# Rescheduling of the h2 weight sums and copies, the last flag check and the first product-weight loads in the decoder's FFN phase

A Trainium2 kernel in raw Bass, reviewed for correctness before it was run.

## The reference

~~~python
import numpy as np
import jax
import jax.numpy as jnp
def _softmax(x, axis=-1):
    return jax.nn.softmax(x, axis=axis)
def _gelu(x):
    return jax.nn.gelu(x, approximate=True)
def _silu(x):
    return jax.nn.silu(x)
def _sigmoid(x):
    return jax.nn.sigmoid(x)
def _layernorm(x, axis=-1, eps=1e-05):
    m = jnp.mean(x, axis=axis, keepdims=True)
    v = jnp.var(x, axis=axis, keepdims=True)
    return (x - m) / jnp.sqrt(v + eps)
def _scatter_add(tgt, idx, src, axis=0):
    return tgt.at[idx].add(src)
def _segment_sum(src, seg, n):
    return jax.ops.segment_sum(src, seg, n)
kernel_name = 'mk_decoder_preln_d1_seqx_r4_41ae4d'
def setup_inputs(seed: int=0):
    np.random.seed(seed)
    _w = jnp.asarray
    def _rec_inputs():
        import jax
        import jax.numpy as jnp
        _rk = jax.random.key(seed)
        x = -0.0003929 + 0.9999 * jax.random.normal(jax.random.fold_in(_rk, 1), (8, 512, 256), jnp.float32)
        _lenS = 512 - jax.random.randint(jax.random.fold_in(_rk, 7), (8,), 0, max(1, 512 // 4) + 1, jnp.int32)
        _lenS2 = 64 - jax.random.randint(jax.random.fold_in(_rk, 8), (8,), 0, max(1, 64 // 4) + 1, jnp.int32)
        _ctx_1024P = jax.random.normal(jax.random.fold_in(_rk, 11), (8, 16, 256), jnp.float32)
        _ctx_1024c = jax.random.dirichlet(jax.random.fold_in(_rk, 511), 0.3 * jnp.ones((16,), jnp.float32), (8, 64))
        _ctx_1024t = jnp.einsum('bsk,bkd->bsd', _ctx_1024c, _ctx_1024P)
        _ctx_1024t = _ctx_1024t * jax.lax.rsqrt(jnp.mean(jnp.square(_ctx_1024t)) + 1e-12) * 0.953939
        ctx_1024 = 2.81802e-05 + 1.00001 * (_ctx_1024t + 0.3 * jax.random.normal(jax.random.fold_in(_rk, 611), (8, 64, 256), jnp.float32))
        _validS = jnp.arange(512)[None, :] < _lenS[:, None]
        _validS2 = jnp.arange(64)[None, :] < _lenS2[:, None]
        _causal = jnp.tril(jnp.ones((512, 512), dtype=bool))
        mask_SxS2_ik1 = jnp.where(jnp.broadcast_to(_validS2[0:1, :], (512, 64)), 1, 0).astype(jnp.int32)
        return (x, ctx_1024, mask_SxS2_ik1)
    x, ctx_1024, mask_SxS2_ik1 = _rec_inputs()
    def _L0_attn_setup():
        import jax, jax.numpy as jnp
        import numpy as np
        import math
        B, T, C = (4, 512, 256)
        H, DQK, DV = (16, 64, 64)
        key = jax.random.key(seed)
        k1, k2, k3, k4, k5 = jax.random.split(key, 5)
        x_q = jax.random.normal(k1, (B, T, C), dtype=jnp.float32)
        w_q = jax.random.normal(k2, (H, DQK, C), dtype=jnp.float32) / math.sqrt(C)
        w_k = jax.random.normal(k3, (H, DQK, C), dtype=jnp.float32) / math.sqrt(C)
        w_v = jax.random.normal(k4, (H, DV, C), dtype=jnp.float32) / math.sqrt(C)
        w_o = jax.random.normal(k5, (DV * H, C), dtype=jnp.float32) / math.sqrt(C)
        return {'x_q': x_q, 'w_q': w_q, 'w_k': w_k, 'w_v': w_v, 'w_o': w_o}
    _L0_attn_all = _L0_attn_setup()
    _L0_attn_in = {k: v for k, v in _L0_attn_all.items() if k in ('w_q', 'w_k', 'w_v', 'w_o')}
    del _L0_attn_all
    def _L0_xattn_setup():
        import jax, jax.numpy as jnp
        import numpy as np
        B, N, M, D_MODEL, D_K, D_V = (8, 512, 512, 256, 256, 256)
        NEG = -1000000000.0
        key = jax.random.key(seed)
        ks = jax.random.split(key, 10)
        s = 1.0 / np.sqrt(D_MODEL)
        return {'querys': jax.random.normal(ks[0], (B, N, D_MODEL), jnp.float32), 'keys': jax.random.normal(ks[1], (B, M, D_MODEL), jnp.float32), 'values': jax.random.normal(ks[2], (B, M, D_MODEL), jnp.float32), 'mask': jax.random.randint(ks[3], (N, M), 0, 2, jnp.int32), 'Wq': jax.random.normal(ks[4], (D_K, D_MODEL), jnp.float32) * s, 'bq': jnp.zeros((D_K,), jnp.float32), 'Wk': jax.random.normal(ks[5], (D_K, D_MODEL), jnp.float32) * s, 'bk': jnp.zeros((D_K,), jnp.float32), 'Wv': jax.random.normal(ks[6], (D_V, D_MODEL), jnp.float32) * s, 'bv': jnp.zeros((D_V,), jnp.float32)}
    _L0_xattn_all = _L0_xattn_setup()
    _L0_xattn_in = {k: v for k, v in _L0_xattn_all.items() if k in ('Wq', 'bq', 'Wk', 'bk', 'Wv', 'bv')}
    del _L0_xattn_all
    def _L0_ffn_setup():
        import jax, jax.numpy as jnp
        import numpy as np
        D_IN, D_HID = (256, 1024)
        def _ternary(key, shape):
            return jax.random.randint(key, shape, -1, 2).astype(jnp.float32)
        def _tlin(x, w, s):
            return jnp.einsum('bsi,oi->bso', x, w) * s
        key = jax.random.key(seed)
        ks = jax.random.split(key, 12)
        inv = lambda fan: 1.0 / np.sqrt(fan).astype(np.float32)
        return {'x': jax.random.normal(ks[0], (4, 512, D_IN), dtype=jnp.float32), 'w1_w': _ternary(ks[1], (D_HID, D_IN)), 'w1_s': jax.random.uniform(ks[2], (D_HID,), dtype=jnp.float32) * inv(D_IN), 'w2_w': _ternary(ks[3], (D_HID, D_IN)), 'w2_s': jax.random.uniform(ks[4], (D_HID,), dtype=jnp.float32) * inv(D_IN), 'h1_w': _ternary(ks[5], (D_HID, D_HID)), 'h1_s': jax.random.uniform(ks[6], (D_HID,), dtype=jnp.float32) * inv(D_HID), 'h2_w': _ternary(ks[7], (D_HID, D_HID)), 'h2_s': jax.random.uniform(ks[8], (D_HID,), dtype=jnp.float32) * inv(D_HID), 'w3_w': _ternary(ks[9], (D_IN, D_HID)), 'w3_s': jax.random.uniform(ks[10], (D_IN,), dtype=jnp.float32) * inv(D_HID)}
    _L0_ffn_all = _L0_ffn_setup()
    _L0_ffn_in = {k: v for k, v in _L0_ffn_all.items() if k in ('w1_w', 'w1_s', 'w2_w', 'w2_s', 'h1_w', 'h1_s', 'h2_w', 'h2_s', 'w3_w', 'w3_s')}
    del _L0_ffn_all
    return {'x': x, 'ctx_1024': ctx_1024, 'mask_SxS2_ik1': mask_SxS2_ik1, 'L0_attn_w_q': _L0_attn_in['w_q'], 'L0_attn_w_k': _L0_attn_in['w_k'], 'L0_attn_w_v': _L0_attn_in['w_v'], 'L0_attn_w_o': _L0_attn_in['w_o'], 'L0_xattn_Wq': _L0_xattn_in['Wq'], 'L0_xattn_bq': _L0_xattn_in['bq'], 'L0_xattn_Wk': _L0_xattn_in['Wk'], 'L0_xattn_bk': _L0_xattn_in['bk'], 'L0_xattn_Wv': _L0_xattn_in['Wv'], 'L0_xattn_bv': _L0_xattn_in['bv'], 'L0_ffn_w1_w': _L0_ffn_in['w1_w'], 'L0_ffn_w1_s': _L0_ffn_in['w1_s'], 'L0_ffn_w2_w': _L0_ffn_in['w2_w'], 'L0_ffn_w2_s': _L0_ffn_in['w2_s'], 'L0_ffn_h1_w': _L0_ffn_in['h1_w'], 'L0_ffn_h1_s': _L0_ffn_in['h1_s'], 'L0_ffn_h2_w': _L0_ffn_in['h2_w'], 'L0_ffn_h2_s': _L0_ffn_in['h2_s'], 'L0_ffn_w3_w': _L0_ffn_in['w3_w'], 'L0_ffn_w3_s': _L0_ffn_in['w3_s']}
def reference(x, ctx_1024, mask_SxS2_ik1, L0_attn_w_q, L0_attn_w_k, L0_attn_w_v, L0_attn_w_o, L0_xattn_Wq, L0_xattn_bq, L0_xattn_Wk, L0_xattn_bk, L0_xattn_Wv, L0_xattn_bv, L0_ffn_w1_w, L0_ffn_w1_s, L0_ffn_w2_w, L0_ffn_w2_s, L0_ffn_h1_w, L0_ffn_h1_s, L0_ffn_h2_w, L0_ffn_h2_s, L0_ffn_w3_w, L0_ffn_w3_s):
    import jax
    import jax.numpy as jnp
    def _L0_attn_ref(x_q, w_q, w_k, w_v, w_o):
        import jax, jax.numpy as jnp
        import numpy as np
        import math
        B, T, C = (4, 512, 256)
        H, DQK, DV = (16, 64, 64)
        q = jnp.einsum('ntc,hdc->nhtd', x_q, w_q)
        k = jnp.einsum('ntc,hdc->nhtd', x_q, w_k)
        v = jnp.einsum('ntc,hdc->nhtd', x_q, w_v)
        a = jnp.einsum('nhtd,nhsd->nhts', q, k) / math.sqrt(q.shape[3])
        t = a.shape[2]
        causal_forbidden = jnp.arange(t)[:, None] < jnp.arange(t)[None, :]
        a = jnp.where(causal_forbidden[None, None], -jnp.inf, a)
        a = jax.nn.softmax(a, axis=3)
        y = jnp.einsum('nhts,nhsd->nthd', a, v).reshape(a.shape[0], t, -1)
        return y @ w_o
    def _L0_xattn_ref(querys, keys, values, mask, Wq, bq, Wk, bk, Wv, bv):
        import jax, jax.numpy as jnp
        import numpy as np
        B, N, M, D_MODEL, D_K, D_V = (8, 512, 512, 256, 256, 256)
        NEG = -1000000000.0
        q = querys @ Wq.T + bq
        k = keys @ Wk.T + bk
        v = values @ Wv.T + bv
        scores = jnp.einsum('bnd,bmd->bnm', q, k)
        scores = jnp.where(mask[None, :, :] == 0, NEG, scores)
        weights = jax.nn.softmax(scores, axis=2)
        out = jnp.einsum('bnm,bmd->bnd', weights, v)
        return out
    def _L0_ffn_ref(x, w1_w, w1_s, w2_w, w2_s, h1_w, h1_s, h2_w, h2_s, w3_w, w3_s):
        import jax, jax.numpy as jnp
        import numpy as np
        D_IN, D_HID = (256, 1024)
        def _ternary(key, shape):
            return jax.random.randint(key, shape, -1, 2).astype(jnp.float32)
        def _tlin(x, w, s):
            return jnp.einsum('bsi,oi->bso', x, w) * s
        h = jax.nn.silu(_tlin(x, w1_w, w1_s)) * _tlin(x, w2_w, w2_s)
        h = jax.nn.gelu(_tlin(h, h1_w, h1_s), approximate=False)
        h = jax.nn.gelu(_tlin(h, h2_w, h2_s), approximate=False)
        return _tlin(h, w3_w, w3_s)
    x = x + _L0_attn_ref(_layernorm(x, axis=-1), L0_attn_w_q, L0_attn_w_k, L0_attn_w_v, L0_attn_w_o)
    x = x + _L0_xattn_ref(_layernorm(x, axis=-1), ctx_1024, ctx_1024, mask_SxS2_ik1, L0_xattn_Wq, L0_xattn_bq, L0_xattn_Wk, L0_xattn_bk, L0_xattn_Wv, L0_xattn_bv)
    x = x + _L0_ffn_ref(_layernorm(x, axis=-1), L0_ffn_w1_w, L0_ffn_w1_s, L0_ffn_w2_w, L0_ffn_w2_s, L0_ffn_h1_w, L0_ffn_h1_s, L0_ffn_h2_w, L0_ffn_h2_s, L0_ffn_w3_w, L0_ffn_w3_s)
    return x
_drawn_inputs = setup_inputs
def setup_inputs(seed=0):
    import zlib
    import numpy as np
    out = dict(_drawn_inputs(seed))
    spreads = {'L0_xattn_bq': (0.0, 0.1), 'L0_xattn_bk': (0.0, 0.1), 'L0_xattn_bv': (0.0, 0.1)}
    factors = {}
    for name, (base, spread) in spreads.items():
        noise = np.random.default_rng([zlib.crc32(name.encode()), seed]).standard_normal(out[name].shape)
        drawn = base * np.exp(spread * noise) if base else spread * noise
        out[name] = jnp.asarray(drawn.astype(out[name].dtype))
    for name, factor in factors.items():
        out[name] = (out[name] * factor).astype(out[name].dtype)
    return out
~~~

## The kernel before

This version passed the check below.

Parts that the change does not touch are left out, as marked.

~~~python
import concourse.bass as bass
from concourse import mybir
from contextlib import ExitStack
B, T, C, H = 8, 512, 256, 16
NT = 4
NEG = -1e30
EPS = 1e-5
NG, NP = B * H, B * H // 2
FIRST_BYTE = 16512
class Waits:
    def __init__(self, e):
        self.e, self.at = e, {}
    def wait_ge(self, sem, n):
        if n > self.at.get(sem.name, 0):
            self.at[sem.name] = n
            self.e.wait_ge(sem, n)
HEAD = {
    "PE": """
        idle.0 rows.0.0 rows.0.1 idle.1 v.0 k.0 q.0 k.1 v.1 v.2 S.0.3 S.0.2 S.0.1 q.1 v.3 S.1.3 S.1.2 k.2 T.0.2
        v.4 T.0.1 T.0.0 S.1.1 q.2 k.3 AV.0.0 AV.0.1 S.2.3 T.1.2 S.2.2 q.3 T.1.1 S.2.1 T.1.0 k.4 q.4 v.5 S.3.3
        S.3.2 AV.1.0 AV.1.1 T.2.0 T.2.2 v.6 v.7 T.2.1 S.3.1 AV.2.0 S.4.3 AV.2.1 O.1 T.3.2 S.4.2 T.3.0 S.4.1
        T.3.1 k.5 q.5 AV.3.0 AV.3.1 O.2 S.5.3 S.5.2 T.4.2 T.4.0 k.6 rows.1.0 T.4.1 S.5.1 AV.4.0 rows.1.1 q.6
# ... lines 23 to 53 left out
BATCH = {
# ... lines 55 to 100 left out
TAIL = {
    "PE": """
# ... lines 103 to 109 left out
        S.63.3 S.63.2 xv.0 xv.1 xf.0 xf.1 T.62.1 S.63.1 T.62.0 xc xs.0 AV.62.0 O.61 AV.62.1 T.63.0 T.63.2 xpt.0
        T.63.1 O.62 xo.0.0 xo.0.1 AV.63.0 AV.63.1 xv.2 xv.3 xt.0.1.0 xt.0.1.1 ft.2 O.63 O.64 g.0.0 u.0.0 g.0.1
        u.0.1 g.0.2 u.0.2 g.0.3 u.0.3 g.0.4 u.0.4 g.0.5 u.0.5 g.0.6 u.0.6 g.0.7 u.0.7 ft.3""",
    "ACT": """
        yo.52.0 e.53.1.0 e.53.0.1 yo.52.1 e.53.0.0 vh.56 ph.53.2.0 ph.53.2.1 e.54.3.0 kh.55 e.54.2.0 vh.57
# ... lines 115 to 134 left out
    "DVE": """
# ... lines 136 to 149 left out
        m.61.0.1 m.61.0.0 pl.60.2.1 pl.60.2.0 ys.59.1 kl.62 pl.60.0.1 pl.60.0.0 pl.60.1.0 pl.60.1.1 r.61.2
        xtl.0.0.0 ql.62 ys.60.0 r.61.0 ys.60.1 xtl.0.0.1 os.59 pl.61.2.1 pl.61.2.0 m.62.3.0 m.62.2.1 m.62.3.1
        m.62.2.0 fl.0 pl.61.0.0 m.62.0.0 os.60 fl.1 pl.61.1.1 m.62.1.0 pl.61.0.1 kl.63 r.62.2 m.62.1.1 fl.2
        ql.63 m.62.0.1 ys.61.0 fl.3 xka.0 pl.61.1.0 bql xkl.0 r.62.0 xka.1 fl.4 ys.61.1 xkl.1 pl.62.2.0 m.63.2.0
        m.63.2.1 m.63.3.1 pl.62.2.1 xva.0 xva.1 m.63.3.0 xfl.0 fl.5 r.63.2 xfl.1 m.63.1.0 pl.62.1.0 m.63.1.1
        pl.62.0.0 pl.62.1.1 m.63.0.0 pl.62.0.1 m.63.0.1 fl.6 xvl.0 r.63.0 xs1.0 xs2.0 xs3.0 xs4.0 os.61 ys.62.0
        xvl.1 xr.0 ys.62.1 pl.63.0.0 pl.63.2.1 xpl.0 pl.63.0.1 pl.63.1.0 pl.63.1.1 xoa.0.0 os.62 fl.7 pl.63.2.0
        xoa.0.1 lsum.0.1 ys.63.0 fl.8 xva.2 ys.63.1 lnorm.0.1 xva.3 flag.2 fl.9 xtl.0.1.0 xtl.0.1.1 fl.10 fm.2
        fl.11 xvl.2 xvl.3 os.63 os.64 hm.0.0 hm.0.1 hl.0.0 hm.0.2 hl.0.1 hm.0.3 hl.0.2 hl.0.3 hm.0.4 fl.12
        hl.0.4 hm.0.5 lsum.1.0 flag.3 hl.0.5 fm.3 hm.0.6 hm.0.7 lnorm.1.0 hl.0.6 hl.0.7 fl.13 fl.14 fl.15 fl.16""",
    "POOL": """
        yl.51 n.53.3.1 n.53.2.0 n.53.3.0 n.53.2.1 lpow.0.0 yh.52 n.53.1.1 n.53.1.0 n.53.0.1 yl.52 n.53.0.0
        n.54.3.0 n.54.2.1 n.54.3.1 n.54.2.0 n.54.0.0 n.54.1.1 n.54.0.1 n.54.1.0 yh.53 yl.53 n.55.3.1 n.55.2.1
        n.55.3.0 n.55.0.1 n.55.1.0 n.55.1.1 n.55.0.0 yh.54 yl.54 n.55.2.0 n.56.2.1 n.56.3.1 n.56.3.0 n.56.2.0
        n.56.1.1 n.56.0.0 n.56.0.1 n.56.1.0 yh.55 yl.55 n.57.2.1 n.57.2.0 n.57.3.0 n.57.3.1 n.57.1.0 n.57.0.0
        n.57.0.1 yh.56 yl.56 n.57.1.1 n.58.3.0 n.58.2.0 n.58.3.1 n.58.2.1 n.58.0.0 n.58.1.0 yh.57 yl.57 n.58.0.1
        n.58.1.1 n.59.3.0 n.59.2.0 n.59.2.1 n.59.0.1 n.59.3.1 n.59.1.0 n.59.0.0 yh.58 yl.58 n.59.1.1 n.60.2.1
        n.60.3.0 n.60.2.0 n.60.3.1 n.60.0.0 n.60.1.1 n.60.0.1 n.60.1.0 yh.59 yl.59 n.61.3.1 n.61.2.0 n.61.2.1
        n.61.3.0 n.61.0.0 n.61.0.1 n.61.1.1 n.61.1.0 yh.60 yl.60 n.62.2.1 n.62.3.0 n.62.2.0 n.62.3.1 n.62.0.1
        n.62.1.0 n.62.0.0 n.62.1.1 yh.61 yl.61 n.63.2.1 pz n.63.3.1 n.63.3.0 n.63.2.0 n.63.1.1 n.63.0.1 n.63.0.0
        n.63.1.0 yh.62 yl.62 lpow.0.1 yh.63 yl.63 hh.0.0 hh.0.2 hh.0.4 lpow.1.0""",
    "SP": """
        xload.0 st.6 mb ld.0 ld.1 ld.2 ld.3 ld.6 ld.5 ld.4 ld.7 ld.8 ld.9 ld.10 ld.11 ld.13 ld.14 st.7 ld.12
        ld.15 xload.1 ld.16""",
}
def steps(text):
    return [(k, *map(int, a)) for k, *a in (t.split(".") for t in text.split())]
def batch(engine, c):
    out = []
    for t in BATCH[engine].split():
        kind, lag, *a = t.split(":")
        if kind in ("ls", "lc", "rs", "ln0", "ln2", "tt2", "rows", "rows_high", "rows_low"):
            n, end = c + int(lag), B
        else:
            n, end = 8 * c + 6 + int(lag), NP + (kind in ("O", "os"))
        if n < end:
            out.append((kind, n, *map(int, a)))
    return out
BY_BLOCK = 2
SUM_H = {3: "sumld", 5: "sums", 6: "sumst", 7: "sumlook"}
def later():
    ln = ("lsum", "lpow", "lnorm")
    def xs(b):
        return [(f"xs{k}", b) for k in range(1, 5)] + [("xe", b), ("xr", b)]
    def xt(b, which):
        return [(k, b, which, j) for k in ("xt", "xth", "xtl")[b >= BY_BLOCK:] for j in range(2)]
    def norm(b, which):
        return [(k, b, which) for k in ln] + [("tv" if which else "tt", b)] * (b >= BY_BLOCK)
    def xpt(b):
        return [("xpt", b), ("xph", b), ("xpl", b)]
    def xo(b):
        return [(k, b, tt) for k in ("xo", "xoa") for tt in range(2)] + [("xst", b)] + norm(b, 1)
    def also(b, at):
        n = b + 1
        out = []
        if n < B:
            first = 1 if b == 0 else 0
            if at == (("h", 0) if b == 0 else ("w", 7)):
                out += xt(n, 0)
            if at == ("h", first):
                out += [("xs", n), ("xsc", n), ("xd", n), ("xsr", n)]
            if at == ("h", 0):
                out.append(("xload2", n))
            if at == ("h", first + 1):
                out += xs(n)
            if at == ("h", first + 2):
                out += xpt(n)
            if at == ("h", first + 3):
                out += xo(n)
            if at == ("h", 6):
                out += xt(n, 1)
        if at == ("h", 7) and b + 2 < B:
            out += norm(b + 2, 0) + [("td", b + 2)]
            if b + 3 < B:
                out.append(("xload", b + 3))
        return out
    o = [("s3",), ("xload", 2)]
    o.insert(0, ("xst", 0))
    look = 0
    for b in range(B):
        if b == B - 1:
            o.append(("flag", 1))
        if b:
            for m in range(8):
                o += [(k, b, m) for k in ("g", "u", "silu", "hm")]
                if b == B - 1 and m == 2:
                    o += [("ft", 1), ("fm", 1)]
                if m:
                    o += [("hh", b, m - 1), ("hl", b, m - 1)]
                if b == B - 1 and m in (3, 5):
                    o.append(("w3", m // 2 - 1))
                if (b, m) == (1, 0):
                    o.append(("sumcp",))
                if b < 7 and m in (2, 5):
                    o.append(("sumld" if m == 2 else "sums", b))
                if b == B - 1 and m == 5:
                    o += [("src", 0, "11"), ("wld", 0)]
            o += [("hh", b, 7), ("hl", b, 7)] + also(b, ("w", 7))
        if b == B - 1:
            loads = [("src", 0, "21"), ("wld", 1), ("src", 0, "12"), ("src", 0, "22")] + [("wld", i) for i in range(2, 6)]
        for m in range(8):
            if (b, m) == (0, 0):
                o += [("h", 0, 0)] + also(0, ("h", 0)) + [("gelu", 0, 0), ("hst", 0, 0), ("big", 15)]
            elif (b, m) == (0, 1):
                o += [("h", 0, 1)] + also(0, ("h", 1)) + [("gelu", 0, 1), ("hst", 0, 1), ("big", 16)]
            elif (b, m) == (0, 3):
                o += [("h", 0, 3), ("ft", 0), ("fm", 0), ("gelu", 0, 3), ("hst", 0, 3)] + also(0, ("h", 3))
            else:
                o += [(k, b, m) for k in ("h", "gelu", "hst")] + also(b, ("h", m))
            if b == 0 and m == 2:
                o.append(("flag", 0))
            if 0 < b < 6 and m < 2:
                o.append(("look", 2 * b - 2 + m))
            if (0 < b < 6 and m == 0) or (b < 5 and m == 2):
                o.append(("lookld", look))
                look += 1
            if 1 <= b < 7 and m in (0, 5):
                o.append(("sumst" if m == 0 else "sumlook", b))
            if b in (0, 6) and m in SUM_H:
                o.append((SUM_H[m], b and 7))
            if b == B - 1:
                o.append(loads[m])
                if 1 < m < 6:
                    o += [(k, 0, 0, m - 2) for k in ("oh", "ol")]
                if m == 6:
                    o += [("tsum", 0, j, k) for j in range(3) for k in range(4)]
    o.append(("use", 1))
    o.append(("wld", 6))
    for p in range(B // 2):
        o += pair(p)
    return o
PRODUCTS = 7
QUARTER = {1: 0, 4: 1, 5: 2, 6: 3}
def pair(p):
    o = []
    last = p == B // 2 - 1
    def after(i, m):
        if i == 0:
            return [("s1", p, m)]
        if i == 1:
            return [("c11", p, m)]
        return [(("u2", "u3", "c21", "c22", "c12")[i - 2], p, m)]
    def split(q, m):
        return [("ge", p, q, m)] * (q > 0) + [("Gh", p, q, m), ("Gl", p, q, m)]
    for i in range(PRODUCTS):
        new = (p, i + 1) if i < PRODUCTS - 1 else (p + 1, 0)
        for m in range(4):
            o.append(("prod", p, i, m))
            if new[0] < B // 2:
                o += [("oh", *new, m), ("ol", *new, m)]
            if m:
                o += after(i, m - 1)
            if m > 1 and i in QUARTER:
                o += split(QUARTER[i], m - 2)
        o += after(i, 3)
        if i in QUARTER:
            o += split(QUARTER[i], 2) + split(QUARTER[i], 3)
        if i == 0:
            if p:
                o += [("go", p - 1, 3), ("of", 2 * p - 1), ("xg", 2 * p + 1)]
            o += [("tsum", p, 3, k) for k in range(4)]
        if i == 2:
            o.append(("go", p, 0))
            if p == 0:
                o += [("xg", 0), ("xg", 1)]
        if 2 <= i <= 5 and not last:
            o.append(("src", p + 1, ("11", "12", "22", "21")[i - 2]))
        if i == 5:
            if not last:
                o += [("tsum", p + 1, j, k) for j in range(3) for k in range(4)]
            o += [("go", p, 1), ("of", 2 * p)]
            if not last:
                o.append(("xg", 2 * p + 2))
    o.append(("go", p, 2))
    if last:
        o += [("go", p, 3), ("of", 2 * p + 1)]
    return o
LOOP = range(6)
ORDER = {engine: steps(HEAD[engine]) + [i for c in LOOP for i in batch(engine, c)] + steps(TAIL[engine])
# ... lines 329 to 331 left out
def counted(engine, *kinds):
    seq = [i for i in ORDER[engine] if i[0] in kinds]
    return {i[1:] if len(kinds) == 1 else i: n + 1 for n, i in enumerate(seq)}
def program(nc, A, out):
    RMAX = bass.bass_isa.ReduceOp.max
    f32, f32r, i32 = mybir.dt.float32, mybir.dt.float32r, mybir.dt.int32
    ACT, ALU, AX = mybir.ActivationFunctionType, mybir.AluOpType, mybir.AxisListType
    root = ExitStack()
    x1_d = nc.dram_tensor("x1_scratch", (B, T, C), f32, kind="Internal").ap()
    x2_d = nc.dram_tensor("x2_scratch", (B, T, C), f32, kind="Internal").ap()
    xt_d = nc.dram_tensor("xt_scratch", (B, 4, 128, 256), f32, kind="Internal").ap()
    xa_d = nc.dram_tensor("xa_scratch", (B, 4, 128, 256), f32, kind="Internal").ap()
    ws_d = nc.dram_tensor("ws_scratch", (7, 128, 2048), f32, kind="Internal").ap()
    h_d = nc.dram_tensor("h_scratch", (B, 8, 128, T), f32, kind="Internal").ap()
# ... lines 346 to 349 left out
    def sem(name):
        return root.enter_context(nc.semaphore(name))
    def at(kb, name, shape, dt=f32):
        return nc.alloc_sbuf_tensor_at(name, shape, dt, offset=FIRST_BYTE + round(1024 * kb))
    psum = [root.enter_context(nc.psum_tensor(f"bank{i}", [128, 512], f32)) for i in range(8)]
# ... lines 355 to 364 left out
    L = 1.65625
    Wq = at(L, "Wq", [128, 2, 2, 1024], f32r)
    Wk = at(L + 16, "Wk", [128, 2, 2, 1024], f32r)
    Wv = at(L + 32, "Wv", [128, 2, 2, 1024], f32r)
    Vb = [at(L + k, f"V{i}", [128, NT, 4, 256], f32r) for i, k in enumerate((48, 148))]
    XTb = [at(L + 64 + 8 * i, f"XT{i}", [128, 2, 2, 512], f32r) for i in range(2)]
    xn = at(L + 80, "xn", [128, NT, 256])
    xb = [at(L + k, f"x{i}", [128, NT, 256]) for i, k in enumerate((88, 202, 84))]
    Kb = [at(L + k, f"K{i}", [128, 2, 512], f32r) for i, k in enumerate((92, 100))]
    Qb = [at(L + k, f"Q{i}", [128, 2, 512], f32r) for i, k in enumerate((96, 104))]
    Pb = [at(L + 108 + 10 * i, f"P{i}", [128, 2, 1280]) for i in range(2)]
    PT = at(L + 128, "PT", [128, 2, 2, 1280], f32r)
# ... lines 377 to 398 left out
    qf = [at(L + 88 + 2 * i, f"qf{i}", [128, 512]) for i in range(2)]
    xs = [at(L + k, f"xs{i}", [128, NT, 256]) for i, k in enumerate((84, 118))]
    xns = at(L + 80, "xns0", [128, NT, 256])
    vT = at(L + 100, "vT", [128, 4, 2, 256], f32r)
# ... lines 403 to 410 left out
    go = at(L + 122, "go", [128, 1024])
    hw = [at(L + k, f"hw{m}", [128, 2, 1024], f32r) for m, k in enumerate((148, 156, 128, 136, 164, 172, 180, 188))]
    Hb = [at(L + k, f"Hb{m}", [128, 2, 512], f32r) for m, k in enumerate((32, 36, 40, 48, 52, 56, 60, 144))]
    gt = [at(L + k, f"gt{i}", [128, 512]) for i, k in enumerate((46, 126, 196))]
    kbias = at(L + 200, "kbias", [128, 512])
    stC = at(L + 202, "stageC", [128, 1024])
    opb = [at(L + k, f"op{i}", [128, 4, 2, 512], f32r) for i, k in enumerate((0, 172))]
    srcb = [at(L + k, f"src{i}", [128, 4, 512]) for i, k in enumerate((64, 16, 24, 72, 80))]
    wset = [at(L + k, f"ws{i}", [128, 4, 4, 128], f32r) for i, k in enumerate((108, 198, 148, 156, 128, 136, 164))]
    sA = at(L + 188, "sA", [128, 4, 512])
    uB = at(L + 48, "uB", [128, 4, 512])
    G = [at(L + k, f"G{i}", [128, 2, 512], f32r) for i, k in enumerate((32, 36, 40, 44, 56, 60, 144, 122))]
    Gf = [at(L + k + 2, f"Gf{i}", [128, 512]) for i, k in enumerate((32, 36, 40, 44, 56, 60, 144, 122))]
    xg = [at(L + k, f"xg{i}", [128, NT, 256]) for i, k in enumerate((118, 88))]
    fout = [at(L + k, f"ft{i}", [128, 512]) for i, k in enumerate((126, 196))]
    s_const = sem("s_const")
    s_cld = [sem(f"s_cld{k}") for k in range(5)]
# ... lines 428 to 443 left out
    flat = lambda w, i: w[:, i, :, :].rearrange("p k f -> p (k f)")
    own = (slice(0, 64), slice(64, 128))
    OFF = {0: 0, 1: 512, 3: 896, 2: 1024}
    POFF = {3: 0, 2: 512, 1: 896, 0: 1152}
    S_COLS = {3: (0, 512), 2: (0, 384), 1: (0, 256), 0: (256, 384)}
# ... lines 449 to 453 left out
    for name, W, scale, c, a, b, k in (
# ... lines 455 to 460 left out
        t = stage[k].rearrange("p (k f) -> p k f", k=2) if c is None else stage[k][:, 0:b - a]
        apieces.append((src, part(W, 0, c, a, b), part(W, 1, c, a, b), scale, t, k))
    for c in range(2):
        cs = slice(c * 1024, c * 1024 + 1024)
        apieces.append((A["wo"][:, cs], flat(Wo, 0)[:, cs], flat(Wo, 1)[:, cs], 1.0, stage[5 + c], 5 + c))
    again = {7: 3, 8: 5, 9: 6}
    K_W, Q_W, V_W, O_W = (1, 5), (2, 7), (3, 8), 10
    STAGED = {(0, 0): 2, (0, 1): 3, (1, 0): 8, (1, 1): 5}
    banks, earlier = {}, {}
    user, turn = [None] * 8, 0
    for item in ORDER["PE"]:
        if item[0] == "prod":
            use = (item[3],)
        elif item[0] == "go" and item[2] in (0, 2):
            use = (4, 5) if item[2] == 0 else (6, 7)
        elif item[0] in ("S", "T"):
            use, turn = (turn % 8, (turn + 1) % 8), turn + 2
        elif item[0] in ("rows", "k", "q", "v", "AV", "O", "xk", "xf", "xc", "xv", "xs", "xsr", "xpt", "xt", "xo", "ft", "g", "u", "h"):
            use, turn = (turn % 8,), turn + 1
        else:
            continue
        banks[item] = [psum[k] for k in use]
        earlier[item] = [user[k] for k in use if user[k] is not None]
        for j, k in enumerate(use):
            user[k] = (item, j)
    bank = {item: b[0] for item, b in banks.items()}
    def read_done(item, j):
# ... lines 488 to 509 left out
        if kind == "xv":
            return s_xvf, n + 1
        if kind == "xs" and n:
            return s_xsc, n
        if kind in ("xs", "xsr"):
# ... lines 515 to 523 left out
        if kind == "u":
            return s_h, 8 * n + a[1] + 1
        if kind == "ft":
            return s_flag, FLAGS.index(n) + 1
        if kind == "h":
# ... lines 529 to 564 left out
    def pe_attention(e, w):
# ... lines 566 to 583 left out
        def project(P, kind):
            b, fs = P // 8, slice(P % 8 * 128, P % 8 * 128 + 128)
            W, X = (Wk if kind == "k" else Wq), XTb[b % 2]
            out, = claim(w, (kind, P))
# ... lines 588 to 592 left out
        def values(n):
            Hf, t = divmod(n, 4)
            b, hh = divmod(Hf, 2)
            X = XTb[b % 2]
            out, = claim(w, ("v", n))
            ts, fs = slice(t * 128, t * 128 + 128), slice(hh * 512, hh * 512 + 512)
            w.wait_ge(s_alo, V_W[hh])
            w.wait_ge(s_xlo, xT_done(b))
# ... lines 601 to 603 left out
        def scores(P, i0):
            Q, K = Qb[P % 2], Kb[P % 2]
            out = claim(w, ("S", P, i0))
            w.wait_ge(s_qklo, 2 * P + 2)
            for i in ((1, 0) if i0 == 1 else (i0,)):
                qs, at = slice(i * 128, i * 128 + 128), slice(*S_COLS[i])
                for k, (x, y) in enumerate(((0, 0), (0, 1), (1, 0))):
                    for a in range(2):
                        m = e.matmul(out[a][:, at], Q[own[a], x, qs], K[own[a], y, 0:128 * (i + 1)], start=k == 0,
# ... lines 613 to 625 left out
        def weighted(P, a):
            V = Vb[P // 4 % 2]
# ... lines 628 to 639 left out
        def out_product(L):
# ... lines 641 to 644 left out
            for t in (2 * tt, 2 * tt + 1):
                o, ts = out[:, t % 2 * 256:t % 2 * 256 + 256], slice(t * 128, t * 128 + 128)
                for i in range(2):
                    P = 2 * Qr + i
                    Y = Yb[P % 4]
# ... lines 650 to 690 left out
    def dve_attention(e, w):
# ... lines 692 to 759 left out
        def row_max(P, i, a):
# ... lines 761 to 765 left out
            else:
                w.wait_ge(s_const, 5)
                w.wait_ge(s_alo, STAGED[P, a])
            e.tensor_tensor_reduce(P_tile(P, i, a), banks["S", P, max(i, 1)][a][:, slice(*S_COLS[i])], cmask[:, 512 - n:512], -1.0, 3.0e38,
                                   ALU.add, ALU.min, stats[P % 4][:, k:k + 1]).then_inc(s_max, 1)
        def recip(P, i0):
# ... lines 772 to 783 left out
    def pool_attention(e, w):
# ... lines 785 to 798 left out
        def y_low(P):
            Y = Yb[P % 4]
# ... lines 801 to 849 left out
    LN = [i[1:] for i in ORDER["DVE"] if i[0] == "lsum"]
    XT = [i[1:3] for i in ORDER["DVE"] if i[0] == "xtl" and i[3] == 0]
# ... lines 852 to 870 left out
    s_look, s_and = sem("s_look"), sem("s_and")
    s_sld, s_sst, s_ssum, s_slook = sem("s_sld"), sem("s_sst"), sem("s_ssum"), sem("s_slook")
    s_sand, s_wcp = sem("s_sand"), sem("s_wcp")
    s_src, s_T2 = [sem(f"s_src{k}") for k in range(5)], sem("s_T2")
    s_ws = [sem(f"s_ws{k}") for k in range(3)]
# ... lines 876 to 887 left out
    ct = A["ctxT"].rearrange("p k n -> p (k n)")
    for src, dst, cs, k in ((ct, ctr, 0, 0), (ct, ctr, 1, 1), (A["xwk"], XWk, 0, 0), (A["xwq"], XWq, 0, 1),
                            (A["xwv"], XWv, 0, 0)):
        c = slice(cs * 512, cs * 512 + 512)
        pieces.append((src[:, c], fl4(dst, 0)[:, c], fl4(dst, 1)[:, c], halves[k], k))
    for W, n, tiles in ((w1, "w1", "BA"), (w2, "w2", "BA")):
        for k in range(2):
            cs = slice(k * 1024, k * 1024 + 1024)
            pieces.append((A[n][:, cs], W[:, 0, k, :], W[:, 1, k, :], *wholes[tiles[k]]))
    for m in range(8):
        pieces.append((A["h1"][m], hw[m][:, 0, :], hw[m][:, 1, :], *wholes["FBACFBAC"[m]]))
    ld_at = [16 * len([q for q in pieces[:j + 1] if q[4] == p[4]]) for j, p in enumerate(pieces)]
    tile_after = {2: (0,), 3: (1,), 4: (2,), 7: (5,), 8: (6,), 10: (7,), 11: (8,), 13: (9,), 14: (10,), 15: (11,), 16: (12,)}
# ... lines 901 to 917 left out
    SET = (0, 1, 2, 4, 6, 5, 3)
    add_at, ge_at = counted("DVE", "u2", "u3", "c21", "c22", "c12"), counted("ACT", "c11", "ge")
    def roles(p):
# ... lines 921 to 923 left out
        return r
    def loads(p, role):
        at = roles(p)[role]
        n = sum(roles(q)[x] == at for q in range(p + 1) for x in ("11", "12", "22", "21"))
# ... lines 928 to 957 left out
    POOL_HI = (0, 2, 4)
    FLAGS = (2, 3, 0, 1)
    LOOKED = {2: 4, 3: 8, 0: 12}
# ... lines 961 to 963 left out
    def pe_rest(e, w, steps):
# ... lines 965 to 993 left out
        for item in ORDER["PE"]:
# ... lines 995 to 1108 left out
            elif kind == "h":
# ... lines 1110 to 1114 left out
                hidden(out, lambda i, c: Hb[c][:, i, :], m, lambda c: (s_hlo, 8 * b + c + 1),
                       {(0, 0): 3, (0, 4): 0}.get((b, m)), b + 1 if m == (2 if b == 0 else 1) and b + 1 < B else 0).then_inc(s_hid, 1)
            elif kind == "prod":
                p, i, m = a
# ... lines 1119 to 1123 left out
                with e.If_ne(low, 0):
                    for k in range(4):
                        for part in range(2):
                            n = e.matmul(out[:, :], W[:, m, k, :].bitcast(f32), x[:, k, part, :].bitcast(f32),
                                         start=fresh and k == part == 0, stop=k == 3 and part == 1, skip_group_check=True)
                    n.then_inc(s_pr, 1)
                with e.Else():
                    for k in range(4):
                        for part in range(2):
                            n = e.matmul(out[:, :], W[:, m, k, :], x[:, k, part, :], start=fresh and k == part == 0,
                                         stop=k == 3 and part == 1, skip_group_check=True)
                    n.then_inc(s_pr, 1)
            elif kind == "go":
# ... lines 1137 to 1140 left out
                w.wait_ge(s_w3lo, 2)
                rows = [slice(t * 128, t * 128 + 128) for t in range(NT)]
                k0, first = 4 * (q in (1, 2)), q in (0, 2)
                for j in range(2):
                    at = [out[j][:, 256 * t:256 * t + 256] for t in range(2)]
                    for c in range(4):
                        g = G[slot(p, q, c)]
                        for part in range(2):
                            w.wait_ge((s_Ghi, s_Glo)[part], 4 * (4 * p + q) + c + 1)
                            for t in range(2):
                                n = e.matmul(at[t], g[:, part, rows[2 * j + t]], w3[0][:, k0 + c, :],
                                             start=first and c == part == t == 0, stop=c == 3 and part == 1,
                                             skip_group_check=True)
                            if c == 3 and part == 0:
                                with e.If_ne(low, 0):
                                    for k in range(4):
# ... lines 1157 to 1163 left out
    def act_rest(e, w, steps):
        def copy(dst, src):
            return e.activation(dst, src, ACT.Copy)
        for item in ORDER["ACT"]:
# ... lines 1168 to 1249 left out
            elif kind == "silu":
# ... lines 1251 to 1263 left out
                e.activation(gt[n % 3][:, :], bank["g", b, m][:, :], ACT.Silu,
                             scale=s1c[:, 0, m:m + 1]).then_inc(s_silu, 1)
            elif kind == "hh" and a[1] not in POOL_HI:
                b, m = a
                n = 8 * b + m
# ... lines 1269 to 1326 left out
    def dve_rest(e, w, steps):
        def minus(dst, x, y):
            return e.tensor_tensor(dst, x, y.bitcast(f32), ALU.subtract)
        for item in ORDER["DVE"]:
# ... lines 1331 to 1370 left out
            elif kind == "lnorm":
# ... lines 1372 to 1374 left out
                w.wait_ge(s_x2T, min(2 * LN.index((b, which)), 4 * BY_BLOCK))
                if which and b >= BY_BLOCK:
                    w.wait_ge(s_xtt, 4 * (b - BY_BLOCK + 1))
                elif b > BY_BLOCK:
# ... lines 1379 to 1398 left out
            elif kind == "tv":
# ... lines 1400 to 1402 left out
                for r in range(4):
                    for q in range(4):
                        rs, qs = slice(32 * r, 32 * r + 32), slice(32 * q, 32 * q + 32)
                        x = xns[rs, :, :].rearrange("p t (k q j) -> p q k t j", k=2, q=4)[:, q]
                        y = xtd[qs, :].rearrange("p (k t r i) -> p r k t i", k=2, t=NT, r=4)[:, r]
# ... lines 1408 to 1497 left out
            elif kind == "hl":
# ... lines 1499 to 1501 left out
                minus(Hb[m][:, 1, :], g[:, :], Hb[m][:, 0, :]).then_inc(s_hlo, 1)
            elif kind == "flag":
                i = a[0]
                if i == 1:
                    w.wait_ge(s_rest, len(looks))
                    w.wait_ge(s_slook, 8)
                    r = rmax[1][:, 0:len(looks) + 8]
                else:
                    w.wait_ge(s_big, LOOKED[i])
                    r = rmax[0][:, 0:LOOKED[i]]
                e.tensor_reduce(flags[:, 2 * i:2 * i + 1], r, AX.X, ALU.max).then_inc(s_found, 1)
            elif kind == "fm":
                w.wait_ge(s_ft, FLAGS.index(a[0]) + 1)
                e.tensor_reduce(flags[0:1, 2 * a[0] + 1:2 * a[0] + 2], bank["ft", a[0]][0:1, 0:128], AX.X, ALU.max).then_inc(s_flag, 1)
            elif kind == "look":
                k = a[0]
# ... lines 1518 to 1522 left out
            elif kind == "w3":
                cs = slice(a[0] * 1024, a[0] * 1024 + 1024)
                w.wait_ge(s_w3hi, a[0] + 1)
                minus(w3f[1][:, cs], stage3[a[0]], w3f[0][:, cs]).then_inc(s_w3lo, 1)
            elif kind == "sumlook":
                j = a[0]
                bits = stC[:, :].bitcast(i32)
                w.wait_ge(s_sst, 16 * j + 16)
                e.tensor_scalar(bits, bits, 0xFFF, None, ALU.bitwise_and).then_inc(s_sand, 1)
                w.wait_ge(s_sand, j + 1)
                e.tensor_reduce(rmax[1][:, len(looks) + j:len(looks) + j + 1], bits, AX.X, ALU.max,
                                apply_absolute_value=True).then_inc(s_slook, 1)
            elif kind == "ol":
                p, i, k = a
# ... lines 1537 to 1581 left out
    def pool_rest(e, w, steps):
        for item in ORDER["POOL"]:
# ... lines 1584 to 1590 left out
            elif kind == "lpow":
                w.wait_ge(s_ln2, ln_at(*a) + 3)
                e.tensor_tensor(sm[:, :, 8:9], sm[:, :, 8:9], half[:, :].rearrange("p (t o) -> p t o", o=1),
                                ALU.pow).then_inc(s_rstd2, 1)
            elif kind == "hh" and a[1] in POOL_HI:
                b, m = a
                n = 8 * b + m
# ... lines 1598 to 1606 left out
                e.tensor_scalar(Hb[m][:, 0, :], gt[n % 3][:, :], 1.0, 1.0, ALU.mult, ALU.mult).then_inc(s_hhi[0], 1)
            elif kind == "sums":
                j = a[0]
                x = [stC[:, 256 * q:256 * q + 256] for q in range(4)]
# ... lines 1611 to 1617 left out
            elif kind == "tsum":
# ... lines 1619 to 1622 left out
                if j == 0:
                    w.wait_ge(*loads(p, "22"))
                    w.wait_ge(*loads(p, "12"))
                    if p:
                        w.wait_ge(s_olo, 28 * p)
# ... lines 1628 to 1630 left out
                else:
                    if j == 1:
                        w.wait_ge(*loads(p, "11"))
                    else:
                        w.wait_ge(s_olo, 28 * p + 4 * (j - 2) + k + 1)
                    w.wait_ge(s_T2, 16 * p + 4 * (j - 1) + k + 1)
                e.tensor_tensor(out, x, y, ALU.subtract).then_inc(s_T2, 1)
    def sp_rest(e, w):
        for item in ORDER["SP"]:
# ... lines 1640 to 1666 left out
            elif kind == "s3":
                w.wait_ge(s_T, T_P0)
                e.dma_start(s3b[:, :], A["s3"].broadcast_to([128, 256])).then_inc(s_cld[4], 16)
            elif kind == "xload2" and a[0]:
                b = a[0]
                w.wait_ge(s_ln2, ln_at(b - 1, 1) + 4)
# ... lines 1673 to 1682 left out
                e.dma_start(xt_d[b].rearrange("q p f -> p q f"), xtt[:, :, :]).then_inc(s_xts, 16)
                w.wait_ge(s_xts, 16 * (b - BY_BLOCK + 1))
                for q in range(4):
                    e.dma_start(xtd[32 * q:32 * q + 32, :].rearrange("p (a f) -> p a f", a=4),
                                xt_d[b, q].rearrange("(a p) f -> p a f", a=4)).then_inc(s_xtd, 16)
            elif kind == "xst":
                w.wait_ge(s_xacc2, 2 * a[0] + 2)
                e.dma_start(x2_v[a[0]], xs[0][:, :, :]).then_inc(s_x2st, 16)
            elif kind == "hst":
                b, m = a
                n = 8 * b + m
                w.wait_ge(s_gelu, n + 1)
                e.dma_start(h_d[b, m], go_[n % 2]).then_inc(s_hst[n % 2], 16)
            elif kind == "lookld":
                k = a[0]
                if k == 0:
                    for s in staged_done((15,)):
                        w.wait_ge(*s)
                w.wait_ge(s_rest, k)
                e.dma_start(stA[:, :], looks[k]).then_inc(s_look, 16)
            elif kind == "w3":
                k = a[0]
                if k == 0:
                    w.wait_ge(s_rest, len(looks))
                else:
                    w.wait_ge(s_ln2, ln_at(B - 1, 1) + 4)
                    w.wait_ge(s_x2st, 16 * B)
                e.dma_start(stage3[k], A["w3"][:, k * 1024:k * 1024 + 1024]).then_inc(s_wl3[k], 16)
            elif kind == "sumld":
                j = a[0]
                m, cs = j // 2, slice(256 * (j % 2), 256 * (j % 2) + 256)
                if j == 0:
                    for s in staged_done((15,)):
                        w.wait_ge(*s)
                w.wait_ge(s_slook, j)
                for i in range(2):
                    e.dma_start(stC[:, 512 * i:512 * i + 512].rearrange("p (h f) -> p h f", h=2),
                                A["h2"][m + 4 * i].rearrange("p (h f) -> p h f", h=2)[:, :, cs]).then_inc(s_sld, 16)
            elif kind == "sumcp":
                for q, (m0, cs) in enumerate(((0, slice(0, 512)), (0, slice(512, 1024)), (4, slice(512, 1024)))):
                    e.dma_start(ws_d[(0, 1, 6)[q]].rearrange("p (m f) -> p m f", m=4),
                                A["h2"][m0:m0 + 4, :, cs].rearrange("m p f -> p m f")).then_inc(s_wcp, 16)
            elif kind == "sumst":
                j = a[0]
                m = j // 2
                cs = slice(512 * m + 256 * (j % 2), 512 * m + 256 * (j % 2) + 256)
                w.wait_ge(s_ssum, 4 * j + 4)
                e.dma_start(ws_d[2:6, :, cs].rearrange("s p f -> p s f"),
                            stC[:, :].rearrange("p (s f) -> p s f", s=4)).then_inc(s_sst, 16)
            elif kind == "wld":
                i = a[0]
                w.wait_ge(s_sst, 16 * 8)
                w.wait_ge(s_wcp, 48)
                if i < 2:
                    w.wait_ge(s_xo, 2 * B)
                    w.wait_ge(s_slook, 8)
                else:
                    w.wait_ge(s_hid, 8 * (B - 1) + i - 1)
                    if i > 2:
                        w.wait_ge(s_ws[i % 3], 16 * (i // 3))
                e.dma_start(wset[i][:, :, :, :].bitcast(f32).rearrange("p m k n -> p (m k n)"), ws_d[SET[i]]).then_inc(s_ws[i % 3], 16)
            elif kind == "src":
                p, r = a
                if p == 0:
                    if r != "11":
                        w.wait_ge(s_gu, 16 * B)
                    if r == "11":
                        w.wait_ge(s_w3lo, 2)
                else:
                    i = {"11": 2, "12": 3, "22": 4, "21": 5}[r]
                    w.wait_ge(s_olo, 28 * (p - 1) + 4 * i + 4)
                    w.wait_ge(s_T2, 16 * p)
                b, m0 = 2 * p + (r[1] == "2"), 4 * (r[0] == "2")
                w.wait_ge(s_hst[0], 64 * (b + 1))
                w.wait_ge(s_hst[1], 64 * (b + 1))
                sem_, _ = loads(p, r)
                e.dma_start(srcb[roles(p)[r]][:, :, :], h_d[b, m0:m0 + 4].rearrange("k p t -> p k t")).then_inc(sem_, 16)
            elif kind == "xg":
                b = a[0]
                if b == 0:
                    w.wait_ge(s_ln2, ln_at(B - 1, 0) + 4)
                elif b == 1:
                    w.wait_ge(s_xts, 16 * (B - BY_BLOCK))
                    w.wait_ge(s_xklo, 2)
                else:
                    for j in range(2):
                        w.wait_ge(s_final[2 * (b % 2) + j], 16 * (b // 2))
                w.wait_ge(s_x2st, 16 * (b + 1))
                e.dma_start(xg[b % 2][:, :, :], x2_v[b]).then_inc(s_xg[b % 2], 16)
            elif kind == "of":
                b = a[0]
                for j in range(2):
                    w.wait_ge(s_fs, 2 * (2 * b + j) + 2)
                    e.dma_start(out_v[b][:, 2 * j:2 * j + 2, :], xg[b % 2][:, 2 * j:2 * j + 2, :]).then_inc(s_final[2 * (b % 2) + j], 16)
        for t in range(4):
            w.wait_ge(s_final[t], 16 * (B // 2))
        w.wait_ge(s_x2st, 16 * B)
        for i in range(2):
# ... lines 1781 to 1805 left out
def kernel(**inputs):
# ... lines 1807 to 1810 left out
    I = {k: np.asarray(v) for k, v in inputs.items()}
# ... lines 1812 to 1818 left out
    a = {
# ... lines 1820 to 1833 left out
        "h1": mkt(I["L0_ffn_h1_w"]),
        "h2": mkt(I["L0_ffn_h2_w"]),
        "w3": kt(I["L0_ffn_w3_w"]),
        "sc": np.stack([col(I[f"L0_ffn_{n}_s"]) for n in ("w1", "w2", "h1", "h2")], 1),
        "s3": I["L0_ffn_w3_s"].reshape(1, 256),
    }
    a = {k: np.ascontiguousarray(v) for k, v in a.items()}
    nc = _bacc.Bacc("TRN2", target_bir_lowering=False, num_devices=1)
    aps = {k: nc.dram_tensor(f"in_{k}", v.shape, _mybir.dt.from_np(v.dtype), kind="ExternalInput").ap()
           for k, v in a.items()}
    out = nc.dram_tensor("out_0", (B, T, C), _mybir.dt.float32, kind="ExternalOutput").ap()
# ... lines 1845 to 1848 left out
~~~

## The change

The eight rounds that build summed h2 weights (load, sum, store, look) are spread evenly, one per batch, so that batch 6 no longer carries two. The three DRAM-to-DRAM copies of plain h2 quadrants are issued one per batch in batches 1 to 3 instead of together. The flag that depends on the last round, with its transpose and maximum, moves into the hidden loop of the last batch. The first product-weight load drops its waits for the sums and the looks, so it no longer depends on the sums.

~~~diff
--- before.py
+++ after.py
@@ -185,9 +185,9 @@
         if n < end:
             out.append((kind, n, *map(int, a)))
     return out
 BY_BLOCK = 2
-SUM_H = {3: "sumld", 5: "sums", 6: "sumst", 7: "sumlook"}
+FIRST_SUM = {3: "sumld", 5: "sums", 6: "sumst", 7: "sumlook"}
 def later():
     ln = ("lsum", "lpow", "lnorm")
     def xs(b):
         return [(f"xs{k}", b) for k in range(1, 5)] + [("xe", b), ("xr", b)]
@@ -226,28 +226,24 @@
     o = [("s3",), ("xload", 2)]
     o.insert(0, ("xst", 0))
     look = 0
     for b in range(B):
-        if b == B - 1:
-            o.append(("flag", 1))
         if b:
             for m in range(8):
                 o += [(k, b, m) for k in ("g", "u", "silu", "hm")]
-                if b == B - 1 and m == 2:
-                    o += [("ft", 1), ("fm", 1)]
                 if m:
                     o += [("hh", b, m - 1), ("hl", b, m - 1)]
                 if b == B - 1 and m in (3, 5):
                     o.append(("w3", m // 2 - 1))
-                if (b, m) == (1, 0):
-                    o.append(("sumcp",))
-                if b < 7 and m in (2, 5):
+                if b < 4 and m == 0:
+                    o.append(("sumcp", b - 1))
+                if m in (2, 5):
                     o.append(("sumld" if m == 2 else "sums", b))
                 if b == B - 1 and m == 5:
                     o += [("src", 0, "11"), ("wld", 0)]
             o += [("hh", b, 7), ("hl", b, 7)] + also(b, ("w", 7))
         if b == B - 1:
-            loads = [("src", 0, "21"), ("wld", 1), ("src", 0, "12"), ("src", 0, "22")] + [("wld", i) for i in range(2, 6)]
+            loads = [("src", 0, "21"), ("src", 0, "12"), ("wld", 1), ("src", 0, "22")] + [("wld", i) for i in range(2, 6)]
         for m in range(8):
             if (b, m) == (0, 0):
                 o += [("h", 0, 0)] + also(0, ("h", 0)) + [("gelu", 0, 0), ("hst", 0, 0), ("big", 15)]
             elif (b, m) == (0, 1):
@@ -262,12 +258,14 @@
                 o.append(("look", 2 * b - 2 + m))
             if (0 < b < 6 and m == 0) or (b < 5 and m == 2):
                 o.append(("lookld", look))
                 look += 1
-            if 1 <= b < 7 and m in (0, 5):
-                o.append(("sumst" if m == 0 else "sumlook", b))
-            if b in (0, 6) and m in SUM_H:
-                o.append((SUM_H[m], b and 7))
+            if b and m in (0, 5 if b < B - 1 else 1):
+                o.append(("sumlook" if m else "sumst", b))
+            if b == 0 and m in FIRST_SUM:
+                o.append((FIRST_SUM[m], 0))
+            if b == B - 1:
+                o += [("flag", 1)] * (m == 1) + [("ft", 1), ("fm", 1)] * (m == 3)
             if b == B - 1:
                 o.append(loads[m])
                 if 1 < m < 6:
                     o += [(k, 0, 0, m - 2) for k in ("oh", "ol")]
@@ -1718,11 +1716,12 @@
                 for i in range(2):
                     e.dma_start(stC[:, 512 * i:512 * i + 512].rearrange("p (h f) -> p h f", h=2),
                                 A["h2"][m + 4 * i].rearrange("p (h f) -> p h f", h=2)[:, :, cs]).then_inc(s_sld, 16)
             elif kind == "sumcp":
-                for q, (m0, cs) in enumerate(((0, slice(0, 512)), (0, slice(512, 1024)), (4, slice(512, 1024)))):
-                    e.dma_start(ws_d[(0, 1, 6)[q]].rearrange("p (m f) -> p m f", m=4),
-                                A["h2"][m0:m0 + 4, :, cs].rearrange("m p f -> p m f")).then_inc(s_wcp, 16)
+                q = a[0]
+                m0, cs = ((0, slice(0, 512)), (0, slice(512, 1024)), (4, slice(512, 1024)))[q]
+                e.dma_start(ws_d[(0, 1, 6)[q]].rearrange("p (m f) -> p m f", m=4),
+                            A["h2"][m0:m0 + 4, :, cs].rearrange("m p f -> p m f")).then_inc(s_wcp, 16)
             elif kind == "sumst":
                 j = a[0]
                 m = j // 2
                 cs = slice(512 * m + 256 * (j % 2), 512 * m + 256 * (j % 2) + 256)
@@ -1730,15 +1729,16 @@
                 e.dma_start(ws_d[2:6, :, cs].rearrange("s p f -> p s f"),
                             stC[:, :].rearrange("p (s f) -> p s f", s=4)).then_inc(s_sst, 16)
             elif kind == "wld":
                 i = a[0]
-                w.wait_ge(s_sst, 16 * 8)
                 w.wait_ge(s_wcp, 48)
+                if i:
+                    w.wait_ge(s_slook, 8)
                 if i < 2:
                     w.wait_ge(s_xo, 2 * B)
-                    w.wait_ge(s_slook, 8)
                 else:
                     w.wait_ge(s_hid, 8 * (B - 1) + i - 1)
+                    w.wait_ge(s_sst, 16 * 8)
                     if i > 2:
                         w.wait_ge(s_ws[i % 3], 16 * (i // 3))
                 e.dma_start(wset[i][:, :, :, :].bitcast(f32).rearrange("p m k n -> p (m k n)"), ws_d[SET[i]]).then_inc(s_ws[i % 3], 16)
             elif kind == "src":
~~~

## The check

The check is the build for the chip, then a run in the instruction-level simulator with its race detector on. The run must end, and the outputs must be finite and agree with the reference within bounds. The ways it can end:

A. it passes
B. a data race: two accesses to the same memory (SBUF, PSUM or DRAM) that nothing orders, a PSUM bank conflict among them
C. a semaphore race: a wait that different increments can meet, or an increment or clear that is not ordered with a wait and can change what the wait sees
D. deadlock or hang: instructions wait on each other for ever, whether the build finds the cycle, the simulator stops, or the run times out
E. NaN or inf turns up in an output or on the way
F. wrong values: finite, but they differ from the reference by more than the check allows
G. a read of memory that was never written or still holds another tile's data, or an access out of bounds
H. the build refuses the kernel: no space, an operand or instruction that the hardware rules do not allow, or a check of the builder such as low-precision accumulation
I. the chip stops the program with an error

## The review, before the run

**Round counts.** `sumld` and `sums` run for b = 0 through `FIRST_SUM`, then for b = 1..7 at m = 2 and 5 of the g/u loop. `sumst` runs at h m = 0. `sumlook` runs at h m = 5, or at m = 1 for b = 7. That gives eight of each, j = 0..7 in order. `s_sst` ends at 128 and `s_slook` at 8, as before. `sumcp` runs for b = 1, 2, 3 with q = 0, 1, 2, so `s_wcp` reaches 48. The only wait on it is for the full 48, so partial completions of different copies cannot satisfy it.

**stC.** `sumld` j waits `s_slook` ≥ j. `sumst` waits `s_ssum` ≥ 4j+4. The in-place AND in `sumlook` waits `s_sst` ≥ 16j+16. Round 7 is now live during batch 7. The only visible later tile over 202..206 is `wset[1]` (198..206), and its load still waits `s_slook` ≥ 8 through `if i:`. The second `w3` stage is ordered by `s_ln2` and `s_x2st`, which suggests xns/xs rather than stC.

**wld 0.** It loses `s_slook` and `s_sst`. It reads `ws_d[0]`, which only `sumcp` writes, while `sumst` writes `ws_d[2:6]`. Its tile (108..116) does not touch stC. SP issues `("src", 0, "11")` just before it, and that waits `s_w3lo` ≥ 2. This DVE increment lies later in DVE order than the old `sumlook` 7, so no DVE ordering is lost. `s_xo` ≥ 16 remains.

**wld 1 and later.** `wld` 1 reads `ws_d[1]`, a copy. Loads 2..6 wait `s_sst` ≥ 128 before reading sums and keep their `s_hid` waits of 57..61 for the hw tiles. `src` 12 ahead of `wld` 1 has its own `s_gu` and `s_hst` conditions.

**Deadlock, batch 7.**
- SP: `sumld` 7, `w3` 0, `w3` 1, `src` 11, `wld` 0, `hst` 7.0, `sumst` 7, `src` 21, `hst` 7.1, `src` 12, `hst` 7.2, `wld` 1.
- POOL: `sums` 7 follows `hh` 7.4 and needs only `sumld` 7, whose `s_slook` ≥ 7 comes from batch 6.
- DVE: `hl` 7.7, `sumlook` 7, `flag` 1, `ol` 0.0.0, `fm` 1.
- PE: h 7.0..7.3, `ft` 1, h 7.4.

`sumlook` 7 needs `sumst` 7, which follows `hst` 7.0 and so needs only h 7.0. `ft` 1 needs `flag` 1. `fm` 1 needs `ft` 1, and nothing before `ft` needs `fm`. `wld` 1 stalls SP on `sumlook` 7, which needs nothing later on SP. No cycle.

**Flag.** `flag` 1 follows `sumlook` 7 and waits `s_rest` and `s_slook` ≥ 8, so all of `rmax[1]` that it reads is written. The order 2, 3, 0, 1 still matches `FLAGS`, so the counts on `s_found`, `s_ft` and `s_flag` hold. `use` 1 still follows.

**PSUM.** Banks are recomputed from `ORDER["PE"]`. `ft` 1 now sits among the last eight bank users before the products. Its release is `s_flag, FLAGS.index(n) + 1` = 4, which `read_done` already returns. h 7.7 reuses the bank of h 7.0, released by its gelu read. The turn count before `prod` is unchanged.

**Numerics.** The same values are computed and the same weights loaded; dtypes are untouched.

**Least trust.** `ft` 1 moved from the g/u loop to after h 7.3. Formerly `hst` 7.1 on SP put `wld` 1 behind it; now `wld` 1 and `ft` 1 are unordered. If the transpose's identity lay inside 198..206 this would be a race. Its offset is in an omitted line. The listed tiles there are kbias, stC and the attention-phase x buffer. An identity needs 512 bytes, and the 1696-byte area below `L` could hold it.

Chances: A 0.88, B 0.05, C 0.01, D 0.03, E 0.005, F 0.015, G 0.005, H 0.004, I 0.001.

Forecast: A.

## The result

The version passed the check. It also gave the right result on a Trainium2 chip.

## An earlier try

An earlier version of this change deadlocked:

~~~text
DeadlockException: Deadlock detected!
simulate(): machine quiescent with 40 timeline(s) still parked — deadlock:
  core 0 I-1882: parked on SemWait { wait: SyncWait { sync_type: semaphore, id: 228, ant_name: Some("s_src2"), wait_mode: sem_ge_imm, wait_value: Some(16), wait_reg: None }, receive_overhead_ns: 8 }
  core 0 I-22421: parked on DeviceAcquire { device: Engine { engine: PE, component: WAIT_STAGE }, role: OTHER, parts: DeviceParts { mask: 65535, mode: 0 } }
  core 0 I-22421: parked on SemWait { wait: SyncWait { sync_type: semaphore, id: 215, ant_name: Some("s_found"), wait_mode: sem_ge_imm, wait_value: Some(4), wait_reg: None }, receive_overhead_ns: 29 }
  core 0 I-22423: parked on DeviceAcquire { device: Engine { engine: PE, component: WAIT_STAGE }, role: OTHER, parts: DeviceParts { mask: 65535, mode: 0 } }
  core 0 I-22424: parked on DeviceAcquire { device: Engine { engine: PE, component: WAIT_STAGE }, role: OTHER, parts: DeviceParts { mask: 65535, mode: 0 } }
  core 0 I-22425: parked on DeviceAcquire { device: Engine { engine: PE, component: WAIT_STAGE }, role: OTHER, parts: DeviceParts { mask: 65535, mode: 0 } }
[cut]
~~~

From that version to this one:

~~~diff
--- before.py
+++ after.py
@@ -1724,25 +1724,26 @@
             elif kind == "sumst":
                 j = a[0]
                 m = j // 2
                 cs = slice(512 * m + 256 * (j % 2), 512 * m + 256 * (j % 2) + 256)
                 w.wait_ge(s_ssum, 4 * j + 4)
                 e.dma_start(ws_d[2:6, :, cs].rearrange("s p f -> p s f"),
                             stC[:, :].rearrange("p (s f) -> p s f", s=4)).then_inc(s_sst, 16)
             elif kind == "wld":
                 i = a[0]
-                w.wait_ge(s_sst, 16 * 8)
                 w.wait_ge(s_wcp, 48)
+                if i:
+                    w.wait_ge(s_slook, 8)
                 if i < 2:
                     w.wait_ge(s_xo, 2 * B)
-                    w.wait_ge(s_slook, 8)
                 else:
                     w.wait_ge(s_hid, 8 * (B - 1) + i - 1)
+                    w.wait_ge(s_sst, 16 * 8)
                     if i > 2:
                         w.wait_ge(s_ws[i % 3], 16 * (i // 3))
                 e.dma_start(wset[i][:, :, :, :].bitcast(f32).rearrange("p m k n -> p (m k n)"), ws_d[SET[i]]).then_inc(s_ws[i % 3], 16)
             elif kind == "src":
                 p, r = a
                 if p == 0:
                     if r != "11":
                         w.wait_ge(s_gu, 16 * B)
                     if r == "11":
~~~

## Which parts matter

Each of these was run through the same check:

- the change without its part at lines 230 to 231 (from `if b == B - 1:`) of the kernel before: deadlocked ("DeadlockException: Deadlock detected! / simulate(): machine quiescent with 13 timeline(s) still parked — deadlock: /   core 0 I-1867: parked on SemWait { wait: SyncWait { sync_type: semaphore, id: 206, ant_name: Some("s_h"), wait_mode: sem_ge_imm, wait_value: Some(57), wait_reg: None }, receive_overhead_ns: 8 }")
- the change without its part at lines 1722 to 1741 (from `for q, (m0, cs) in enumerate(((0, slice(0, 512)), (0, slice(512, 1024)`) of the kernel before: deadlocked ("DeadlockException: Deadlock detected! / simulate(): machine quiescent with 40 timeline(s) still parked — deadlock: /   core 0 I-1888: parked on SemWait { wait: SyncWait { sync_type: semaphore, id: 228, ant_name: Some("s_src2"), wait_mode: sem_ge_imm, wait_value: Some(16), wait_reg: None }, receive_overhead_ns: 8 }")

## Why

**`wld` 0 on the SP queue.** This is the first of two places the runs decide. In batch 7, SP meets `("src", 0, "11"), ("wld", 0)` in the g/u loop at m = 5. `sumst` 7 is queued afterwards, in the h loop at m = 0.

The earlier try kept `w.wait_ge(s_sst, 16 * 8)` on every `wld`. The eight `sumst` rounds give 16 each, so `s_sst` stands at 112 when SP reaches `wld` 0. The last 16 can come only from `sumst` 7, later on the same queue. SP therefore waited for itself.

The printed waits fit. PE was held on `s_found` ≥ 4, which `flag` 1 raises after `s_slook` reaches 8. Another instruction waited for `s_src2` ≥ 16. The load that raises it is most likely a first-pair source load queued behind `wld` 0, but the numbering of the sources is not visible.

The run without the part at lines 1722 to 1741 restores the same waits and hangs on the same `s_src2` value. It also restores the old `sumcp` body, but the earlier try had the new body and hung as well, so the `wld` waits suffice to explain both.

**Dropping the waits is safe.** `wld` 0 reads `ws_d[0]`, which only `sumcp` writes, and `w.wait_ge(s_wcp, 48)` needs all three copies. `sumst` writes `ws_d[2:6]`. The tile of `wld` 0 (108 to 116) does not meet `stC`.

`wld` 1 loads `wset[1]` at 198 to 206, over `stC` at 202 to 206. `if i:` followed by `w.wait_ge(s_slook, 8)` holds it until the last look is done. Without that line the load could overwrite `stC` in round 7; not run. Loads 2, 3, 5 and 6 read sums and load 4 reads the plain copy in `ws_d[6]`, by `SET`; all five keep `s_sst` ≥ 128.

**`flag` 1 on the DVE queue.** At h m = 1 of batch 7 the code appends `sumlook` 7 first and then `("flag", 1)`, which waits `s_slook` ≥ 8.

The run without the removal at lines 230 to 231 leaves a `flag` 1 at the top of batch 7. There DVE stands at the flag with `s_slook` at 7, and `sumlook` 7 lies later on DVE. It hung. The printed wait for `s_h` ≥ 57 fits: 57 is 8·7 + 1, the release count of `u` 7.0, and `hm` 7.0 was queued behind the flag.

**`ft` 1 on PE.** It waits for `s_found` ≥ 4, since flag 1 is fourth in `FLAGS`. The chain is `flag` 1, `sumlook` 7, `sumst` 7, then `hst` 7.0 ahead of that on SP, and so `h` 7.0. PE runs `h` 7.0 to `h` 7.3 before `ft` 1, so everything the flag needs from PE is already issued. Leaving `ft` 1 in the g/u loop would put it ahead of `h` 7.0 and close a cycle; not run.

**`stC` rounds.** `sumld` j waits `s_slook` ≥ j, `sumst` j waits `s_ssum` ≥ 4j + 4, and the in-place AND waits `s_sst` ≥ 16j + 16. Only one `sumst` is in flight at a time, so the shared semaphore is unambiguous.

**Not settled.** Moving `src` 12 ahead of `wld` 1 was not run alone, nor was splitting the copies over three batches. The placement of the identity read by `ft` is in omitted lines; the evidence there is the pass with the race detector on and the right result on the chip.

## On a chip

Little is left open here, because the version also gave the right result on a Trainium2 chip; how far that holds under other DMA timing is not shown by the chip result. The reads of `ws_d` rest on full completion counts (`s_wcp` 48, `s_sst` 128), the one ordering the Trainium skill, "DMA: Bandwidth & Descriptors", gives for a DMA that reads what another wrote.

## The review in hindsight

The forecast of A was right. The deciding step was writing out each queue of batch 7 in order: SP as "`src` 11, `wld` 0, `hst` 7.0, `sumst` 7", DVE as "`sumlook` 7, `flag` 1", and PE with `ft` 1 after h 7.3. From these it could conclude "`sumlook` 7 needs `sumst` 7, which follows `hst` 7.0 and so needs only h 7.0". The overlap of `wset[1]` with `stC` and the kept `s_slook` wait were also correctly found.

One slip: the review has loads 2..6 all "reading sums", but load 4 reads the copy in `ws_d[6]`; the extra wait did no harm. One real gap: the review treats the waits dropped from `wld` 0 as something that must be shown harmless ("no DVE ordering is lost"). Its own SP list shows more. With `sumst` 7 behind `wld` 0, the old `s_sst` ≥ 128 would have stopped SP at 112, so dropping the waits was required. Both the earlier try and the run with lines 1722 to 1741 left out hang there. The same applies to the removed early `flag` 1.

## What to carry to other kernels

When work is moved later in a schedule, list every wait on its semaphores and place each one against the new increment on the same in-order queue. A wait for the full total that sits ahead of the last increment on its own queue hangs, as `wld` 0 did on SP and the early `flag` 1 on DVE. When such a wait is dropped, check separately what it ordered: the data read, the tile overwritten, and which later user still needs it.
